# A change to a kernel

A Trainium2 kernel in raw Bass. Each change is traced through the code before it is run; then its result is given, and at the end why.

## The inputs

From the reference program:

~~~python
kernel_name = 'mk_adaln_d1_jaxref_r8_9651f8'
~~~

The reference program's inputs, by name, type and shape:

~~~text
L0_attn_x: float32 [16, 256, 128]
L0_attn_Wq: float32 [128, 128]
L0_attn_bq: float32 [128]
L0_attn_Wk: float32 [128, 128]
L0_attn_bk: float32 [128]
L0_attn_Wv: float32 [128, 128]
L0_attn_bv: float32 [128]
L0_attn_Wo: float32 [128, 128]
L0_attn_bo: float32 [128]
L0_attn_W1: float32 [128, 512]
L0_attn_b1: float32 [512]
L0_attn_W2: float32 [512, 128]
L0_attn_b2: float32 [128]
L0_attn_g1: float32 [128]
L0_attn_beta1: float32 [128]
L0_attn_g2: float32 [128]
L0_attn_beta2: float32 [128]
L0_ffn_W_r: float32 [128, 128]
L0_ffn_W_k: float32 [128, 128]
L0_ffn_W_v: float32 [128, 128]
L0_ffn_mu_r: float32 [128]
L0_ffn_mu_k: float32 [128]
L0_c: float32 [16, 128]
L0_wmod: float32 [128, 768]
~~~

## The kernel

This version passes the check below. Parts that the changes do not touch are left out, as marked.

~~~python
from contextlib import ExitStack
import numpy as np
import concourse.bass as bass
from concourse import mybir
F32 = mybir.dt.float32
BF16 = mybir.dt.bfloat16
ALU = mybir.AluOpType
ACT = mybir.ActivationFunctionType
S, L, D = 16, 256, 128
NC = L // 128
H, DH = 16, 8
FF = 4
# ... lines 13 to 17 left out
G1, BETA1, MU, B1, BQ, B2, G2, BETA2, BO, COLS = (S + i for i in (0, 1, 2, 4, 8, 9, 10, 11, 12, 15))
CA, CB, SAMCA, SB, MOVE, KEEP, FIRST, SHIFT, ROW, KINDS = 0, 1, 2, 3, 4, 6, 8, 10, 11, 12
G_ROW, GB_ROW, GATE_ROW = range(3)
R_W, K_W = range(2)
DIRECT = 2
BV_PARTS = ((2, 8), (8, 16))
GM_PARTS = ((0, 2), (2, 6), (6, 11), (11, 16))
LAST = S - 1
def build(nc, a, out, scratch):
    with ExitStack() as ctx:
# ... lines 28 to 31 left out
        banks = [ctx.enter_context(nc.psum_tensor(f"bank{i}", [128, 512], F32)) for i in range(8)]
        kqvo = sb("kqvo", [128, 4, D])
        wk, wq, wv, wo = (kqvo[:, i, :] for i in range(4))
        w12 = sb("w12", [128, 2, FF * 128])
        w1, w2 = w12[:, 0, :], w12[:, 1, :].rearrange("p (f d) -> p f d", f=FF)
        mix_w = sb("mix_w", [128, 3, D])
        wrT, wkT, wvT = (mix_w[:, i, :] for i in range(3))
        cols = sb("cols", [128, COLS])
# ... lines 40 to 45 left out
        ones3 = sb("ones3", [128, 128], BF16)
        bq_col = sb("bq_col", [128, 1])
        b1_cols = sb("b1_cols", [128, FF])
        beta1_b2 = sb("beta1_b2", [128, 1])
        neg1 = sb("neg1", [128, 1])
# ... lines 51 to 57 left out
        raw_mod = sb("raw_mod", [128, 4 * S])
        warm = sb("warm", [128, 128])
        mod_rows = sb("mod_rows", [S, 3, D])
        bv_rows = sb("bv_rows", [S, D])
# ... lines 62 to 66 left out
        bias_parts = sb("bias_parts", [128, D], BF16)
        x_all = sb("x_all", [128, S * NC, D])
        bv_row = sb("bv_row", [128, S, D])
        gm_rows = sb("gm_rows", [128, S, 3, D])
        n1 = [sb(f"n1_{p}", [128, NC, D]) for p in range(2)]
        hT = [sb(f"hT{p}", [128, L]) for p in range(2)]
        exp_k = sb("exp_k", [128, NC, D])
        k_sb = sb("k_sb", [128, NC, D])
        exp_q = sb("exp_q", [128, L])
        relu_q = sb("relu_q", [128, L])
        qT = sb("qT", [128, L])
        a_sb = sb("a_sb", [128, D])
        wv_mod = [sb(f"wv_mod{p}", [128, D]) for p in range(2)]
        wv_plus = [sb(f"wv_plus{p}", [128, D + H]) for p in range(2)]
        mean_r, shift_n1, one_pair = (sb(n, [128, NC]) for n in ("mean_r", "shift_n1", "one_pair"))
# ... lines 82 to 86 left out
        ny = sb("ny", [128, NC, D])
        x1T = sb("x1T", [128, L])
        hid = sb("hid", [128, FF, L])
# ... lines 90 to 109 left out
        NORMS = ("n1", "ny", "z", "n3", "end")
# ... lines 111 to 113 left out
        rstd = {n: sb(f"rstd_{n}", [128, NC]) for n in NORMS}
        x_in = [sem(f"x_in{i}") for i in range(4)]
        cols_loaded, kq_loaded = sem("cols_loaded"), sem("kq_loaded")
        wmod_loaded = [sem(f"wmod_loaded{i}") for i in range(2)]
        wvo_loaded, w12_loaded, mix_loaded = map(sem, ("wvo_loaded", "w12_loaded", "mix_loaded"))
# ... lines 119 to 123 left out
        const_pool, const_dve = sem("const_pool"), sem("const_dve")
        tanh_c_ok, silu_ok = sem("tanh_c_ok"), sem("silu_ok")
        warm_ok, gates_turned, rows_ok, raw_ok = map(sem, ("warm_ok", "gates_turned", "rows_ok", "raw_ok"))
        cols_mm, bv_mm, bias_mm, b1_mm = map(sem, ("cols_mm", "bv_mm", "bias_mm", "b1_mm"))
        bq_ok, b1_ok = sem("bq_ok"), sem("b1_ok")
        parts, cols_ok, bv_ok = sem("parts"), sem("cols_ok"), sem("bv_ok")
        gate_ok, shift_cols, pad_ok = sem("gate_ok"), sem("shift_cols"), sem("pad_ok")
        direct_mm, direct_ok = sem("direct_mm"), sem("direct_ok")
# ... lines 132 to 134 left out
        (hT_ok, x1T_ok, expk_ok, expq_ok, attT_ok, hida_ok, hidb_ok, keep_ok, a_ok, tanh_ok, reluk_ok, ksq_ok) = map(
            sem, ("hT_ok x1T_ok expk_ok expq_ok attT_ok hida_ok hidb_ok keep_ok a_ok tanh_ok reluk_ok "
                 "ksq_ok").split())
# ... lines 138 to 148 left out
        mean_ok, shift_n1_ok, xb_ok, wvg_ok, out_ok, wvp_ok = map(sem, "mean_ok shift_n1_ok xb_ok wvg_ok out_ok wvp_ok".split())
# ... lines 150 to 153 left out
        def chunked(bank):
            return bank[:, 0:NC * D].rearrange("p (c d) -> p c d", c=NC)
# ... lines 156 to 158 left out
        def live(s):
            return 0 <= s < S
        def draining(t):
            return t >= S
# ... lines 163 to 168 left out
        def hidden_bank(t):
            return banks[3] if draining(t) else banks[6]
        def need(eng, signal, count, most=S):
            count = min(count, most)
            if count > 0:
                eng.wait_ge(signal, count)
        block = ctx.enter_context(nc.Block())
        @block.sync
        def _(sp):
# ... lines 178 to 187 left out
            def load_bv(i):
                first, end = BV_PARTS[i]
                sp.dma_start(bv_row[:, first:end, :],
                             scratch["bv"][first:end, :].unsqueeze(0).broadcast_to([128, end - first, D])).then_inc(bv_in[i], 16)
            def load_gm(i):
                first, end = GM_PARTS[i]
# ... lines 194 to 217 left out
        def _(act):
            act.dma_start(cols[:, :], a["cols"]).then_inc(cols_loaded, 16)
            act.wait_ge(const_dve, 2)
            nc.scalar.activation(table_load[:, :], neg1[:, :], ACT.Tanh)
            act.dma_start(bias3[:, :], a["bk"].rearrange("(a d) -> a d", a=1).broadcast_to([3, D])).then_inc(bias_loaded, 16)
            act.wait_ge(cols_loaded, 16)
            nc.scalar.activation(tanh_c[:, :], cols[:, 0:S], ACT.Tanh, scale=0.5).then_inc(tanh_c_ok, 1)
            act.wait_ge(pad_ok, 1)
            act.dma_start(bv_pad[0:1, :], a["bv"].rearrange("(a d) -> a d", a=1)).then_inc(bv_loaded, 16)
            def take_n1(s):
                need(act, aks_mm, s - 1)
                need(act, shift_n1_ok, s + 1)
                if s < 5:
                    act.wait_ge(x_in[(0, 1, 2, 2, 3)[s]], 16)
                for c in range(NC):
                    last = nc.scalar.activation(n1[s % 2][:, c, :], x_all[:, NC * s + c, :], ACT.Identity,
                                                scale=rstd["n1"][:, c:c + 1], bias=shift_n1[:, c:c + 1])
# ... lines 235 to 243 stand in the diff
                need(act, attT_mm, s + 1)
                nc.scalar.activation(attT[:, :], banks[0][:, 0:L], ACT.Copy).then_inc(attT_ok, 1)
            def keep_first(s):
                nc.scalar.activation(keepT[:, :, 0:1], modT[:, FIRST:FIRST + 2, s:s + 1], ACT.Copy)
# ... lines 248 to 266 stand in the diff
                    if sc == 0:
                        act.wait_ge(shift_cols, 2)
                    keep_first(sc)
# ... lines 270 to 307 stand in the diff
                    need(act, reluk_ok, sc + 1)
                    nc.scalar.activation(ksqT[:, :], relu_k[:, :], ACT.Square).then_inc(ksq_ok, 1)
                    need(act, prod_ok, sc)
                    need(act, r_mm, sc + 1)
# ... lines 312 to 324 stand in the diff
                act.wait_ge(relu_signal, count)
                nc.scalar.activation(square[:, part], relu[:, part], ACT.Square).then_inc(signal, 1)
            s13, s14 = LAST - 2, LAST - 1
            whole, c0, c1 = slice(0, L), slice(0, 128), slice(128, L)
            act.wait_ge(x1T_mm, S)
            nc.scalar.activation(x1T[:, :], banks[7][:, 0:L], ACT.Identity, scale=cols[:, G1:G1 + 1],
                                 bias=beta1_b2[:, :]).then_inc(x1T_ok, 1)
            def hidden_of_last(f):
                act.wait_ge((w1a_mm, w1b_mm)[f // 2], S + f % 2)
                nc.scalar.activation(hid[:, f, :], banks[(7, 3, 0, 4)[f]][:, 0:L], ACT.Relu,
                                     bias=b1_cols[:, f:f + 1]).then_inc(hid_last, 1)
            def h2_of(s, tile, signal):
                act.wait_ge(h2T_mm, s + 1)
                nc.scalar.activation(tile[:, 1:1 + L], banks[2][:, 0:L], ACT.Identity, scale=mod_col(CB, s),
                                     bias=mod_col(SB, s)).then_inc(signal, 1)
# ... lines 340 to 344 left out
            for c in range(NC):
                last = nc.scalar.activation(n3[:, c, :], x2[s14 % 3][:, c, :], ACT.Identity, scale=rstd["n3"][:, c:c + 1],
                                            bias=shift_n3[:, c:c + 1])
# ... lines 348 to 354 left out
            def h2_of_last(c):
                act.wait_ge(h2T_last[c], 1)
                nc.scalar.activation(h2[1][:, 1 + c * 128:1 + (c + 1) * 128], banks[(7, 3)[c]][:, 0:128], ACT.Identity,
                                     scale=mod_col(CB, LAST), bias=mod_col(SB, LAST)).then_inc(h2_ok[1], 1)
# ... lines 359 to 361 left out
            def tanh_of_last(c):
                act.wait_ge(r_last[c], 1)
                nc.scalar.activation(tanh_last[:, c, :], banks[(4, 1)[c]][:, c * D:(c + 1) * D], ACT.Tanh,
                                     scale=0.5).then_inc(tanh_last_ok[c], 1)
# ... lines 366 to 380 left out
        def _(pool):
# ... lines 382 to 397 left out
            pool.wait_ge(const_dve, 5)
            def norm_scale(name, count):
                need(pool, mv_ok[name], count)
                nc.gpsimd.tensor_tensor(vare[name][:, :], mv[name][:, :, 1], eps[:, :], ALU.add).then_inc(vare_ok[name], 1)
# ... lines 402 to 404 left out
                nc.gpsimd.tensor_tensor(rstd[name][:, :], vare[name][:, :], power[:, :], ALU.pow).then_inc(rstd_ok[name], 1)
            def first_scale(s):
                norm_scale("n1", s + 1)
                need(pool, rstd_ok["n1"], s + 1)
                nc.gpsimd.tensor_tensor(mean_r[:, :], mv["n1"][:, :, 0], rstd["n1"][:, :], ALU.mult).then_inc(mean_ok, 1)
                need(pool, mean_ok, s + 1)
                need(pool, n1_ok, s)
                nc.gpsimd.tensor_tensor(shift_n1[:, :], one_pair[:, :], mean_r[:, :], ALU.subtract).then_inc(shift_n1_ok, 1)
            def plus_row(s):
                need(pool, wvm_ok, s - 1)
                need(pool, kv_mm, s - 1)
                if s == DIRECT:
                    pool.wait_ge(const_pool, 9)
# ... lines 418 to 424 stand in the diff
                pool.wait_ge(gate_ok, 1)
# ... lines 426 to 431 stand in the diff
                pool.wait_ge(cols_loaded, 16)
                nc.gpsimd.tensor_tensor(gate_cols[:, G_ROW:GB_ROW + 1, :], gates[:, 0:1, :].broadcast_to([128, 2, S]),
                                        cols[:, G2:G2 + 2].unsqueeze(2).broadcast_to([128, 2, S]), ALU.mult)
                nc.gpsimd.tensor_scalar(gate_cols[:, GATE_ROW, :], gates[:, 1, :], 0.5, None, ALU.mult).then_inc(gate_ok, 1)
            def gate_weights(s):
                need(pool, v_mm, s - 3)
                pool.wait_ge(gm_in[part_of(GM_PARTS, s)], 16)
                nc.gpsimd.tensor_tensor(gate_tile(s)[:, :], wvT, gm_rows[:, s, GATE_ROW, :], ALU.mult).then_inc(wvg_ok, 1)
            def x_plus_shift(s, tile):
                pool.wait_ge(gm_in[part_of(GM_PARTS, s)], 16)
                nc.gpsimd.tensor_tensor(tile[:, :, :], x_all[:, NC * s:NC * (s + 1), :],
                                        gm_rows[:, s, GB_ROW:GB_ROW + 1, :].broadcast_to([128, NC, D]),
                                        ALU.add).then_inc(xb_ok, 1)
            def take_out(s):
                need(pool, stored[s % 2], 16 * (s // 2), 16 * S)
                need(pool, prod_ok, s + 1)
# ... lines 448 to 453 stand in the diff
                    gate_columns()
                if live(t - 4) and t < S:
                    if sc == 0:
                        pool.wait_ge(mix_loaded, 16)
                    gate_weights(sc)
                if t == MIX_AT:
                    pool.wait_ge(mix_loaded, 16)
                    pool.wait_ge(cols_loaded, 16)
                    nc.gpsimd.tensor_tensor(mix_now[:, :, :], mix_w[:, 0:2, :],
                                            cols[:, MU:MU + 2].unsqueeze(2).broadcast_to([128, 2, D]),
                                            ALU.mult).then_inc(mixw_ok, 1)
# ... lines 465 to 469 left out
                y_first = t == S
# ... lines 471 to 500 left out
            first, second = slice(0, 1), slice(1, 2)
# ... lines 502 to 510 left out
        def _(dve):
# ... lines 512 to 521 left out
            def norm_stats(name, source):
                for c in range(NC):
                    ins = nc.vector.bn_stats(stats[name][:, c, :], source(c))
                ins.then_inc(stats_ok[name], 1)
            def norm_mv(name, count=None):
                if count is not None:
                    dve.wait_ge(const_dve, 1)
                    need(dve, stats_ok[name], count)
                for c in range(NC):
                    ins = nc.vector.bn_aggr(mv[name][:, c, :], stats[name][:, c, :])
                ins.then_inc(mv_ok[name], 1)
# ... lines 533 to 538 left out
            def x_chunk(t):
                return lambda c: x_all[:, NC * t + c, :]
# ... lines 541 to 552 left out
            nc.vector.tensor_tensor(bq_col[:, :], cols[:, BQ:BQ + 1], banks[6][:, 0:1], ALU.subtract).then_inc(bq_ok, 1)
            dve.wait_ge(bias_loaded, 16)
            nc.vector.scalar_tensor_tensor(bias_k[:, :], bias3[:, :], 1.0, banks[6][0:3, D:2 * D], ALU.add,
                                           ALU.subtract).then_inc(parts, 1)
            def bias_part(i):
                source = rest if i else bias_k
                dve.wait_ge(parts, 2 + 2 * i)
                nc.vector.tensor_copy(high[i][:, :], source[:, :]).then_inc(parts, 1)
                dve.wait_ge(parts, 3 + 2 * i)
                dest = bias_parts[0:3, :] if i else rest[:, :]
                nc.vector.scalar_tensor_tensor(dest, high[i][:, :], part_mask[:, i:i + 1], source[:, :], ALU.mult,
                                               ALU.add).then_inc(parts, 1)
            bias_part(0)
            dve.wait_ge(cols_mm, 1)
            nc.vector.tensor_scalar(modT[:, CA, :], banks[1][:, 0:S], 1.0, None, ALU.add).then_inc(cols_ok, 1)
            dve.wait_ge(cols_ok, 1)
            nc.vector.scalar_tensor_tensor(modT[:, SHIFT, :], banks[1][:, S:2 * S], cols[:, BO:BO + 1], modT[:, CA, :], ALU.add,
                                           ALU.subtract)
# ... lines 571 to 584 stand in the diff
                dve.wait_ge(cols_ok, 4)
                for i in range(2):
                    mu = cols[:, MU + i:MU + i + 1]
                    nc.vector.tensor_scalar(modT[:, FIRST + i, :], modT[:, SB, :], mu, None, ALU.mult)
# ... lines 589 to 614 left out
            def step_end(t):
                sd, sc = t - 2, t - 4
# ... lines 617 to 630 left out
            def mix_half(i, s):
                need(dve, (keep_ok, keepk_ok)[i], s + 1)
                nc.vector.scalar_tensor_tensor(mixT[:, i, :], banks[2][:, 0:L], modT[:, MOVE + i, s:s + 1],
                                               keepT[:, i, :], ALU.mult, ALU.add).then_inc((mix_ok, mixk_ok)[i], 1)
            def step(t):
                sa, sb_, sd, sp_, sc = t, t - 1, t - 2, t - 3, t - 4
# ... lines 637 to 641 left out
                def q_elu():
                    need(dve, expq_ok, sa + 1)
                    nc.vector.scalar_tensor_tensor(qT[:, :], exp_q[:, :], 1.0, relu_q[:, :], ALU.min,
                                                   ALU.add).then_inc(q_ok, 1)
                def attention():
                    need(dve, rden_ok, sb_ + 1)
                    for c in range(NC):
                        last = nc.vector.tensor_tensor(att[:, c, :].rearrange("p (h d) -> p h d", h=H),
                                                       u[:, c, 0:D].rearrange("p (h d) -> p h d", h=H),
                                                       rden[:, c, :].unsqueeze(2).broadcast_to([128, H, DH]), ALU.mult)
                    last.then_inc(att_ok, 1)
                y_first = t == S
# ... lines 654 to 668 stand in the diff
                    need(dve, den_ok, sb_ + 1)
                    nc.vector.reciprocal(rden[:, :, :], den[:, :, :]).then_inc(rden_ok, 1)
                if t == S:
                    attention()
                if draining(t):
# ... lines 674 to 677 left out
                if live(t - 1) and not draining(t):
                    attention()
                if live(t):
                    need(dve, expk_ok, sa + 1)
# ... lines 682 to 687 stand in the diff
                        y_stats()
                        norm_mv("ny", sb_ + 1)
                    middle(sp_)
                    if y_first:
# ... lines 692 to 700 stand in the diff
                if live(t - 3):
                    norm_mv("n3", sp_ + 1)
                if t < 3:
                    q_elu()
                if t == 0:
                    direct_weights(1)
# ... lines 707 to 713 stand in the diff
                if live(t - 1) and not y_first and t != 1:
                    norm_mv("ny", sb_ + 1)
                if t == S:
                    gated(sc)
                if live(t - 3) and not y_first:
                    take_n3(t)
                if live(t):
                    if t == 0:
                        dve.wait_ge(const_pool, 9)
# ... lines 723 to 728 stand in the diff
                    dve.wait_ge(b1_mm, 1)
                    nc.vector.tensor_tensor(b1_cols[:, :], cols[:, B1:B1 + FF], banks[6][:, 0:FF], ALU.subtract).then_inc(b1_ok, 1)
            steps(step)
# ... lines 732 to 737 left out
            def vare_of(name, part, count):
                dve.wait_ge(mv_ok[name], count)
                nc.vector.tensor_scalar(vare[name][:, part], mv[name][:, part, 1], EPS_LN, None, ALU.add).then_inc(vare_last, 1)
# ... lines 741 to 807 left out
        def _(pe):
            pe.wait_ge(warm_ok, 1)
            def keep_warm(count):
                for _ in range(count):
                    nc.tensor.matmul(banks[7][:, 0:128], warm[:, :], warm[:, :], start=True, stop=True)
            keep_warm(WARM)
            def modulation_columns(bank, chunks, first=0):
                for i, chunk in enumerate(chunks, first):
                    last = nc.tensor.matmul(bank[:, i * S:(i + 1) * S], wmod[:, chunk * D:(chunk + 1) * D], siluT[:, :],
                                            start=True, stop=True)
                return last
            pe.wait_ge(kq_loaded, 16)
            pe.wait_ge(cols_loaded, 16)
            nc.tensor.matmul(banks[6][:, 0:1], wq, cols[:, BO:BO + 1], start=True, stop=True)
            nc.tensor.matmul(banks[6][0:3, D:2 * D], cols[:, BO:BO + 3], wk, start=True, stop=True).then_inc(bias_mm, 1)
            keep_warm(1)
            pe.wait_ge(silu_ok, 2)
# ... lines 825 to 850 stand in the diff
            def direct_row(s):
                pe.wait_ge(cols_ok, 3)
                pe.wait_ge(wvo_loaded, 16)
                pe.wait_ge(bv_loaded, 16)
                dest = banks[2][:, s * D:(s + 1) * D]
                nc.tensor.matmul(dest, modT[:, ROW, s:s + 1].broadcast_to([128, 128]), wv, start=True, stop=False)
                nc.tensor.matmul(dest, part128[:, :], bv_pad[:, :], start=False, stop=True).then_inc(direct_mm, 1)
            def transpose_in(bank, tile, signal):
                for c in range(NC):
                    last = nc.tensor.transpose(bank[:, c * 128:(c + 1) * 128], tile[:, c, :], ident[:, :])
                last.then_inc(signal, 1)
            def residual_into(bank, tileT, c):
                return nc.tensor.matmul(bank[:, c * D:(c + 1) * D], tileT[:, c * 128:(c + 1) * 128], ident[:, :],
                                        start=(c == 0), stop=False, is_transpose=True)
            def feed_forward_out(f0, f1):
                for f in range(f0, f1):
                    for c in range(NC):
                        last = nc.tensor.matmul(banks[6][:, c * D:(c + 1) * D], hid[:, f, c * 128:(c + 1) * 128], w2[:, f, :],
                                                start=False, stop=(f == FF - 1 and c == NC - 1))
                return last
# ... lines 871 to 875 left out
            def attention_transposes(s):
                need(pe, att_ok, s + 1)
                need(pe, hT_ok, s + 2)
                need(pe, reluk_ok, s - 3)
                transpose_in(banks[0], att, attT_mm)
            def output_product(s):
# ... lines 882 to 888 stand in the diff
                                            start=False, stop=(c == NC - 1))
                last.then_inc(y_mm, 1)
            def attention_product(s):
                if live(s):
                    need(pe, kvs_ok, s + 1)
                    need(pe, q_ok, s + 1)
                    if s == LAST:
                        need(pe, ny_ok, s)
                    for c in range(NC):
                        last = nc.tensor.matmul(attention_bank(s)[:, c * (D + H):(c + 1) * (D + H)],
                                                qT[:, c * 128:(c + 1) * 128], kvs[:, :], start=True, stop=True)
                    last.then_inc(u_mm, 1)
            def mix_products(t):
                sc = t - 4
                if live(t - 4):
# ... lines 904 to 907 left out
                    nc.tensor.matmul(banks[0][:, 0:L], wkT, mixT[:, 1, :], start=True, stop=True).then_inc(kk_mm, 1)
                    need(pe, mix_ok, sc + 1)
                    need(pe, k_ok, sc + 5)
                    for c in range(NC):
# ... lines 912 to 940 stand in the diff
                    n3_transposes(t)
# ... lines 942 to 1018 stand in the diff
                    need(pe, q_ok, sc + 5)
                    need(pe, prod_ok, sc)
                    for c in range(NC):
# ... lines 1022 to 1036 stand in the diff
                return slice(c * 128, (c + 1) * 128)
            def hidden_of_last(f):
                return nc.tensor.matmul(banks[(7, 3, 0, 4)[f]][:, 0:L], w1[:, f * 128:(f + 1) * 128], x1T[:, :],
                                        start=True, stop=True)
            pe.wait_ge(x1T_ok, S)
            hidden_of_last(0).then_inc(w1a_mm, 1)
            pe.wait_ge(hidb_ok, LAST)
            hidden_of_last(1).then_inc(w1a_mm, 1)
            pe.wait_ge(reluk_ok, s13)
            hidden_of_last(2).then_inc(w1b_mm, 1)
            pe.wait_ge(tanh_ok, s13)
            hidden_of_last(3).then_inc(w1b_mm, 1)
            pe.wait_ge(z1_ok, LAST)
# ... lines 1050 to 1159 left out
~~~

## The check

Each version is built for the chip and then run in the instruction-level simulator with its race detector on. The run must end, and the outputs must be finite and agree with the reference within bounds. A version can fail by a data race, a semaphore race, a deadlock, NaN or inf, wrong values, a read of memory that it has not written, or a refusal by the build. The simulator fills memory that was never written with NaN and refuses most reads of bytes that still belong to an earlier tile.

## Change 1, to the kernel above

~~~diff
--- before.py
+++ after.py
@@ -235,9 +235,10 @@
                 last.then_inc(n1_ok, 1)
             take_n1(0)
             act.wait_ge(cols_ok, 2)
-            def raw_columns():
-                act.wait_ge(cols_mm, 2)
-                nc.scalar.activation(raw_mod[:, :], banks[1][:, 0:4 * S], ACT.Copy).then_inc(raw_ok, 1)
+            def raw_columns(i):
+                act.wait_ge(cols_mm, 2 + i)
+                part = slice((2 - 2 * i) * S, (4 - 2 * i) * S)
+                nc.scalar.activation(raw_mod[:, part], banks[1][:, part], ACT.Copy).then_inc(raw_ok, 1)
             def mod_col(kind, s):
                 return modT[:, kind, s:s + 1]
             def attention_turned(s):
@@ -248,19 +249,81 @@
             def keep(i, s):
                 nc.scalar.activation(keepT[:, i, 1:L], banks[2][:, 0:L - 1], ACT.Identity, scale=mod_col(KEEP + i, s),
                                      bias=mod_col(SB, s)).then_inc((keep_ok, keepk_ok)[i], 1)
+            def h_turned(s):
+                need(act, y_mm, s - 1)
+                need(act, hT_mm, s + 1)
+                nc.scalar.activation(hT[s % 2][:, :], banks[0][:, 0:L], ACT.Identity, scale=mod_col(CA, s),
+                                     bias=mod_col(SHIFT, s)).then_inc(hT_ok, 1)
+            def x1_turned(s):
+                need(act, x1T_mm, s + 1)
+                nc.scalar.activation(x1T[:, :], banks[7][:, 0:L], ACT.Identity, scale=cols[:, G1:G1 + 1],
+                                     bias=beta1_b2[:, :]).then_inc(x1T_ok, 1)
+            def k_exponent(s):
+                need(act, k_mm, s + 1)
+                nc.scalar.activation(exp_k[:, :, :], chunked(banks[4]), ACT.Exp, bias=neg1[:, :]).then_inc(expk_ok, 1)
+            def q_exponent(s):
+                need(act, q_ok, s)
+                need(act, q_mm, s + 1)
+                nc.scalar.activation(exp_q[:, :], banks[5][:, 0:L], ACT.Exp, bias=bq_col[:, :])
+            def q_relu():
+                nc.scalar.activation(relu_q[:, :], banks[5][:, 0:L], ACT.Relu, bias=bq_col[:, :]).then_inc(expq_ok, 1)
+            def hidden_out(s, f):
+                if f % 2 == 0:
+                    need(act, (w1a_mm, w1b_mm)[f // 2], s + 1)
+                bank = hidden_bank(s + 2) if f >= 2 else banks[7]
+                last = nc.scalar.activation(hid[:, f, :], bank[:, f % 2 * L:(f % 2 + 1) * L], ACT.Relu, bias=b1_cols[:, f:f + 1])
+                if f % 2:
+                    last.then_inc((hida_ok, hidb_ok)[f // 2], 1)
+            def state_out(s):
+                need(act, aks_mm, s + 1)
+                nc.scalar.activation(a_sb[:, :], banks[3][:, 0:D], ACT.Copy).then_inc(a_ok, 1)
+            def weights_of(s):
+                act.wait_ge(wvo_loaded, 16)
+                need(act, wvp_ok, s - 1 - DIRECT)
+                nc.scalar.activation(wv_mod[s % 2][:, :], wv, ACT.Copy, scale=mod_col(CA, s)).then_inc(wvm_ok, 1)
+            def first_steps():
+                h_turned(0)
+                k_exponent(0)
+                act.wait_ge(bq_ok, 1)
+                q_exponent(0)
+                q_relu()
+                state_out(0)
+                h_turned(1)
+                raw_columns(0)
+                act.wait_ge(bv_mm, 1)
+                nc.scalar.activation(bv_rows[:, :], banks[6][0:S, 2 * D:3 * D], ACT.Copy).then_inc(bv_ok, 1)
+                k_exponent(1)
+                q_exponent(1)
+                raw_columns(1)
+                q_relu()
+                attention_turned(0)
+                state_out(1)
+                take_n1(2)
+                weights_of(2)
+                act.wait_ge(gates_turned, 1)
+                nc.scalar.activation(mod_rows[:, :, :], banks[2][0:S, D:4 * D].rearrange("p (k d) -> p k d", k=3),
+                                     ACT.Copy).then_inc(rows_ok, 1)
+                h_turned(2)
+                k_exponent(2)
+                q_exponent(2)
+                x1_turned(0)
+                q_relu()
+                attention_turned(1)
+                state_out(2)
+                act.wait_ge(b1_ok, 1)
+                for f in range(FF):
+                    hidden_out(0, f)
+                take_n1(3)
+                weights_of(3)
             def step(t):
                 sa, sb_, sd, sc = t, t - 1, t - 2, t - 4
+                if t < 3:
+                    if t == 0:
+                        first_steps()
+                    return
                 if live(t):
-                    need(act, y_mm, sa - 1)
-                    need(act, hT_mm, sa + 1)
-                    nc.scalar.activation(hT[t % 2][:, :], banks[0][:, 0:L], ACT.Identity, scale=mod_col(CA, sa),
-                                         bias=mod_col(SHIFT, sa)).then_inc(hT_ok, 1)
-                if t == 1:
-                    raw_columns()
-                if live(t - 2):
-                    need(act, x1T_mm, sd + 1)
-                    nc.scalar.activation(x1T[:, :], banks[7][:, 0:L], ACT.Identity, scale=cols[:, G1:G1 + 1],
-                                         bias=beta1_b2[:, :]).then_inc(x1T_ok, 1)
+                    h_turned(sa)
+                x1_turned(sd)
                 if live(t - 4):
                     need(act, mix_ok, sc)
                     need(act, h2T_mm, sc + 1)
@@ -270,38 +333,17 @@
                     keep(R_W, sc)
                     keep(K_W, sc)
                 if live(t):
-                    need(act, k_mm, sa + 1)
-                    nc.scalar.activation(exp_k[:, :, :], chunked(banks[4]), ACT.Exp, bias=neg1[:, :]).then_inc(expk_ok, 1)
-                    if t == 0:
-                        act.wait_ge(bq_ok, 1)
-                    if t == 1:
-                        attention_turned(0)
-                    need(act, q_ok, sa)
-                    need(act, q_mm, sa + 1)
-                    nc.scalar.activation(exp_q[:, :], banks[5][:, 0:L], ACT.Exp, bias=bq_col[:, :])
-                    nc.scalar.activation(relu_q[:, :], banks[5][:, 0:L], ACT.Relu, bias=bq_col[:, :]).then_inc(expq_ok, 1)
-                if live(t - 2):
-                    if sd == 0:
-                        act.wait_ge(b1_ok, 1)
-                    need(act, w1a_mm, sd + 1)
-                    nc.scalar.activation(hid[:, 0, :], banks[7][:, 0:L], ACT.Relu, bias=b1_cols[:, 0:1])
-                if live(t - 1) and t != 1:
-                    attention_turned(sb_)
-                if live(t - 2):
-                    nc.scalar.activation(hid[:, 1, :], banks[7][:, L:2 * L], ACT.Relu, bias=b1_cols[:, 1:2]).then_inc(hida_ok, 1)
-                if live(t - 2):
-                    need(act, w1b_mm, sd + 1)
-                    for f in range(2, FF):
-                        last = nc.scalar.activation(hid[:, f, :], hidden_bank(t)[:, (f - 2) * L:(f - 1) * L], ACT.Relu,
-                                                    bias=b1_cols[:, f:f + 1])
-                    last.then_inc(hidb_ok, 1)
+                    k_exponent(sa)
+                    q_exponent(sa)
+                    q_relu()
+                hidden_out(sd, 0)
+                attention_turned(sb_)
+                for f in range(1, FF):
+                    hidden_out(sd, f)
                 if live(t):
-                    need(act, aks_mm, sa + 1)
-                    nc.scalar.activation(a_sb[:, :], banks[3][:, 0:D], ACT.Copy).then_inc(a_ok, 1)
-                if DIRECT <= t + 1 < S:
-                    act.wait_ge(wvo_loaded, 16)
-                    need(act, wvp_ok, sa - DIRECT)
-                    nc.scalar.activation(wv_mod[(t + 1) % 2][:, :], wv, ACT.Copy, scale=mod_col(CA, sa + 1)).then_inc(wvm_ok, 1)
+                    state_out(sa)
+                if live(t + 1):
+                    weights_of(t + 1)
                 if live(t - 4):
                     need(act, kk_mm, sc + 1)
                     nc.scalar.activation(relu_k[:, :], banks[0][:, 0:L], ACT.Relu).then_inc(reluk_ok, 1)
@@ -312,13 +354,6 @@
                     nc.scalar.activation(tanh_r[:, :, :], chunked(banks[4]), ACT.Tanh, scale=0.5).then_inc(tanh_ok, 1)
                 if live(t + 1):
                     take_n1(t + 1)
-                if t == 1:
-                    act.wait_ge(gates_turned, 1)
-                    nc.scalar.activation(mod_rows[:, :, :], banks[2][0:S, D:4 * D].rearrange("p (k d) -> p k d", k=3),
-                                         ACT.Copy).then_inc(rows_ok, 1)
-                if t == 0:
-                    act.wait_ge(bv_mm, 1)
-                    nc.scalar.activation(bv_rows[:, :], banks[6][0:S, 2 * D:3 * D], ACT.Copy).then_inc(bv_ok, 1)
             steps(step)
             def squared_relu(bank, relu, square, part, relu_signal, signal, count):
                 nc.scalar.activation(relu[:, part], bank[:, part], ACT.Relu).then_inc(relu_signal, 1)
@@ -418,7 +453,7 @@
                 pool.wait_ge(bv_in[part_of(BV_PARTS, s)], 16)
                 nc.gpsimd.tensor_tensor(wv_plus[s % 2][:, 0:D], wv_mod[s % 2][:, :], bv_row[:, s, :], ALU.add).then_inc(wvp_ok, 1)
             first_scale(0)
-            def gate_columns():
+            def gate_parts():
                 raw = raw_mod[:, 2 * S:4 * S].rearrange("p (k s) -> p k s", k=2)
                 pool.wait_ge(raw_ok, 1)
                 nc.gpsimd.tensor_scalar(gate_sign[:, :, :], raw, 0.0, 0.5, ALU.is_ge, ALU.subtract).then_inc(gate_ok, 1)
@@ -426,6 +461,7 @@
                 nc.gpsimd.tensor_tensor(gate_size[:, :, :], gate_sign[:, :, :], raw, ALU.mult).then_inc(gate_ok, 1)
                 pool.wait_ge(gate_ok, 2)
                 nc.gpsimd.tensor_scalar(gate_pos[:, :, :], gate_size[:, :, :], 0.125, 4.0, ALU.max, ALU.mult).then_inc(gate_ok, 1)
+            def gate_columns():
                 pool.wait_ge(gate_ok, 3)
                 nc.gpsimd.tensor_tensor(gates[:, :, :], gate_sign[:, :, :], gate_pos[:, :, :], ALU.mult).then_inc(gate_ok, 1)
                 pool.wait_ge(gate_ok, 4)
@@ -448,6 +484,8 @@
                 nc.gpsimd.tensor_tensor(out_sb[s % 2][:, :, :], x2[s % 3][:, :, :], prod[:, :, :], ALU.add).then_inc(out_ok, 1)
             def step(t):
                 sa, sb_, sd, sp_, sc = t, t - 1, t - 2, t - 3, t - 4
+                if t == 1:
+                    gate_parts()
                 if live(t + 1):
                     first_scale(sa + 1)
                 if t == 1:
@@ -571,14 +609,23 @@
             nc.vector.tensor_tensor(modT[:, SAMCA, :], banks[1][:, S:2 * S], modT[:, CA, :], ALU.subtract).then_inc(cols_ok, 1)
             dve.wait_ge(cols_ok, 2)
             nc.vector.tensor_scalar(modT[:, ROW, :], modT[:, SAMCA, :], 1.0 / 128, None, ALU.mult).then_inc(cols_ok, 1)
+            dve.wait_ge(x_in[1], 16)
+            norm_stats("n1", x_chunk(1))
+            dve.wait_ge(mean_ok, 1)
+            norm_mv("n1", 2)
             bias_part(1)
+            def second_n1(c):
+                if c == 0:
+                    dve.wait_ge(shift_n1_ok, 2)
+                return nc.vector.tensor_scalar(n1[1][:, c, :], x_all[:, NC + c, :], rstd["n1"][:, c:c + 1],
+                                               shift_n1[:, c:c + 1], ALU.mult, ALU.add)
             def direct_weights(s):
                 dve.wait_ge(direct_mm, DIRECT)
                 dve.wait_ge(wvo_loaded, 16)
                 nc.vector.scalar_tensor_tensor(wv_plus[s][:, 0:D], wv, modT[:, CA, s:s + 1], banks[2][:, s * D:(s + 1) * D],
                                                ALU.mult, ALU.add).then_inc(direct_ok, 1)
             def second_columns():
-                dve.wait_ge(raw_ok, 1)
+                dve.wait_ge(raw_ok, 2)
                 nc.vector.tensor_scalar(modT[:, CB, :], raw_mod[:, 0:S], 1.0, None, ALU.add)
                 nc.vector.tensor_copy(modT[:, SB, :], raw_mod[:, S:2 * S]).then_inc(cols_ok, 1)
             def shift_columns():
@@ -654,15 +701,20 @@
                 def y_stats():
                     need(dve, y_mm, sb_ + 1)
                     norm_stats("ny", lambda c: y[:, c, :])
-                if live(t + 1):
-                    if t in (0, 1, 3):
+                if t == 0:
+                    second_n1(0)
+                if live(t + 1) and t:
+                    if t in (1, 3):
                         dve.wait_ge(x_in[(1, 2, 2, 3)[t]], 16)
                     norm_stats("n1", x_chunk(t + 1))
                     need(dve, stats_ok["n1"], sa + 2)
+                    if t == 1:
+                        need(dve, mean_ok, sa + 1)
+                        norm_mv("n1")
                 if live(t - 1):
                     need(dve, u_mm, sb_ + 1)
                     nc.vector.tensor_scalar(den[:, :, :], u[:, :, D:D + H], EPS_ATTN, None, ALU.add).then_inc(den_ok, 1)
-                if live(t + 1):
+                if live(t + 1) and t > 1:
                     need(dve, mean_ok, sa + 1)
                     norm_mv("n1")
                 if live(t - 1):
@@ -682,6 +734,7 @@
                     nc.vector.scalar_tensor_tensor(k_sb[:, :, :], exp_k[:, :, :], 1.0, chunked(banks[4]), ALU.min,
                                                    ALU.max).then_inc(k_ok, 1)
                 if t == 0:
+                    second_n1(1).then_inc(n1_ok, 1)
                     direct_weights(0)
                 if live(t - 3):
                     if y_first:
@@ -692,9 +745,6 @@
                         normalise("ny", ny, lambda c: y[:, c, :], sb_ + 1, ny_ok)
                     need(dve, x2_ok, sp_ + 1)
                     norm_stats("n3", lambda c: x2_p[:, c, :])
-                if t == 1:
-                    y_stats()
-                    norm_mv("ny", 1)
                 if live(t - 4) and not draining(t):
                     mix_half(K_W, sc)
                     mix_half(R_W, sc)
@@ -707,7 +757,7 @@
                 if t == 2:
                     second_columns()
                     shift_columns()
-                if live(t - 1) and not y_first and t != 1:
+                if live(t - 1) and not y_first:
                     y_stats()
                 if live(t) and not (t < 3):
                     q_elu()
@@ -723,6 +773,8 @@
                     need(dve, kv_mm, sa + 1)
                     need(dve, u_mm, sa)
                     nc.vector.tensor_tensor(kvs[:, :], banks[3][:, 0:D + H], mask[:, :], ALU.mult).then_inc(kvs_ok, 1)
+                if t == 1:
+                    norm_mv("ny", 1)
                 if live(t - 1) and not y_first:
                     normalise("ny", ny, lambda c: y[:, c, :], sb_ + 1, ny_ok)
                 if t == 1:
@@ -825,26 +877,22 @@
             pe.wait_ge(wmod_loaded[0], 16)
             modulation_columns(banks[1], (1, 0)).then_inc(cols_mm, 1)
             keep_warm(WARM_N1)
-            def second_modulation(part):
+            def second_modulation(chunks, first):
                 pe.wait_ge(wmod_loaded[1], 16)
                 pe.wait_ge(cols_ok, 3)
-                if part == 0:
-                    modulation_columns(banks[1], (4, 3))
-                else:
-                    modulation_columns(banks[1], (2, 5), 2).then_inc(cols_mm, 1)
+                modulation_columns(banks[1], chunks, first).then_inc(cols_mm, 1)
             def turn_gates():
                 pe.wait_ge(gate_ok, 5)
                 pe.wait_ge(direct_ok, DIRECT)
                 for i in range(3):
                     last = nc.tensor.transpose(banks[2][0:S, (1 + i) * D:(2 + i) * D], gate_cols[:, i, :], ident[:, :])
                 last.then_inc(gates_turned, 1)
-            def hidden_bias():
-                pe.wait_ge(w12_loaded, 16)
-                pe.wait_ge(bv_ok, 1)
-                for f in range(FF):
+            def hidden_bias(f0, f1):
+                for f in range(f0, f1):
                     last = nc.tensor.matmul(banks[6][:, f:f + 1], w1[:, f * 128:(f + 1) * 128], cols[:, B2:B2 + 1],
                                             start=True, stop=True)
-                last.then_inc(b1_mm, 1)
+                if f1 == FF:
+                    last.then_inc(b1_mm, 1)
             def bv_product():
                 nc.tensor.matmul(banks[6][0:S, 2 * D:3 * D], modT[:, ROW, :], wv, start=True, stop=False)
                 nc.tensor.matmul(banks[6][0:S, 2 * D:3 * D], part128[:, 0:S], bv_pad[:, :], start=False, stop=True).then_inc(bv_mm, 1)
@@ -882,7 +930,7 @@
                 need(pe, attT_ok, s + 1)
                 need(pe, ny_ok, s)
                 if s == 0:
-                    pe.wait_ge(raw_ok, 1)
+                    pe.wait_ge(raw_ok, 2)
                 for c in range(NC):
                     residual_into(banks[1], hT[s % 2], c)
                     last = nc.tensor.matmul(banks[1][:, c * D:(c + 1) * D], attT[:, c * 128:(c + 1) * 128], wo,
@@ -912,29 +960,105 @@
                         last = nc.tensor.matmul(banks[4][:, c * D:(c + 1) * D], mixT[:, 0, c * 128:(c + 1) * 128], wrT,
                                                 start=True, stop=True)
                     last.then_inc(r_mm, 1)
+            def k_product(s):
+                need(pe, hT_ok, s + 1)
+                need(pe, k_ok, s)
+                need(pe, tanh_ok, s - 4)
+                nc.tensor.matmul(chunked(banks[4]), ones3[:, :], bias_parts[:, :].unsqueeze(1).broadcast_to([128, NC, D]),
+                                 start=True, stop=False)
+                for c in range(NC):
+                    last = nc.tensor.matmul(banks[4][:, c * D:(c + 1) * D], hT[s % 2][:, c * 128:(c + 1) * 128],
+                                            wk, start=False, stop=(c == NC - 1))
+                last.then_inc(k_mm, 1)
+            def q_product(s):
+                need(pe, q_ok, s)
+                need(pe, prod_ok, s - 4)
+                nc.tensor.matmul(banks[5][:, 0:L], wq, hT[s % 2][:, :], start=True, stop=True).then_inc(q_mm, 1)
+            def state_product(s):
+                need(pe, k_ok, s + 1)
+                need(pe, kvs_ok, s)
+                need(pe, att_ok, s)
+                for c in range(NC):
+                    last = nc.tensor.matmul(banks[3][:, 0:D], n1[s % 2][:, c, :], k_sb[:, c, :], start=(c == 0),
+                                            stop=(c == NC - 1))
+                last.then_inc(aks_mm, 1)
+            def value_of_state(s):
+                need(pe, a_ok, s + 1)
+                if s < DIRECT:
+                    pe.wait_ge(direct_ok, s + 1)
+                else:
+                    need(pe, wvp_ok, s - 1)
+                nc.tensor.matmul(banks[3][:, 0:D + H], a_sb[:, :], wv_plus[s % 2][:, :], start=True, stop=True).then_inc(kv_mm, 1)
+            def n1_transposes(s):
+                need(pe, n1_ok, s + 1)
+                need(pe, attT_ok, s - 1)
+                need(pe, reluk_ok, s - 4)
+                transpose_in(banks[0], n1[s % 2], hT_mm)
+            def ny_transposes(s):
+                need(pe, ny_ok, s + 1)
+                need(pe, hida_ok, s)
+                transpose_in(banks[7], ny, x1T_mm)
+            def hidden_product(s, f):
+                bank = hidden_bank(s + 2) if f >= 2 else banks[7]
+                return nc.tensor.matmul(bank[:, f % 2 * L:(f % 2 + 1) * L], w1[:, f * 128:(f + 1) * 128], x1T[:, :],
+                                        start=True, stop=True)
+            def first_steps():
+                pe.wait_ge(const_pool, 4)
+                n1_transposes(0)
+                direct_row(0)
+                direct_row(1)
+                pe.wait_ge(parts, 6)
+                pe.wait_ge(const_dve, 7)
+                k_product(0)
+                q_product(0)
+                bv_product()
+                state_product(0)
+                n1_transposes(1)
+                second_modulation((2, 5), 2)
+                value_of_state(0)
+                k_product(1)
+                attention_product(0)
+                q_product(1)
+                pe.wait_ge(raw_ok, 1)
+                second_modulation((4, 3), 0)
+                pe.wait_ge(w12_loaded, 16)
+                pe.wait_ge(bv_ok, 1)
+                hidden_bias(0, 2)
+                attention_transposes(0)
+                state_product(1)
+                output_product(0)
+                value_of_state(1)
+                turn_gates()
+                n1_transposes(2)
+                attention_product(1)
+                hidden_bias(2, FF)
+                k_product(2)
+                q_product(2)
+                attention_transposes(1)
+                ny_transposes(0)
+                state_product(2)
+                need(pe, x1T_ok, 1)
+                hidden_product(0, 0)
+                hidden_product(0, 1).then_inc(w1a_mm, 1)
+                pe.wait_ge(b1_ok, 1)
+                hidden_product(0, 2)
+                hidden_product(0, 3).then_inc(w1b_mm, 1)
+                output_product(1)
+                value_of_state(2)
+                need(pe, hidb_ok, 1)
+                for c in range(NC):
+                    residual_into(banks[6], x1T, c)
+                feed_forward_out(0, FF).then_inc(z_mm, 1)
             def step(t):
                 sa, sb_, sd, sc = t, t - 1, t - 2, t - 4
-                def hidden_product(f):
-                    bank = hidden_bank(t) if f >= 2 else banks[7]
-                    return nc.tensor.matmul(bank[:, f % 2 * L:(f % 2 + 1) * L], w1[:, f * 128:(f + 1) * 128], x1T[:, :],
-                                            start=True, stop=True)
+                if t < 3:
+                    if t == 0:
+                        first_steps()
+                    return
                 if live(t):
-                    need(pe, n1_ok, sa + 1)
-                    need(pe, attT_ok, sa - 1)
-                    need(pe, reluk_ok, sa - 4)
-                    if t == 0:
-                        pe.wait_ge(const_pool, 4)
-                    transpose_in(banks[0], n1[t % 2], hT_mm)
+                    n1_transposes(sa)
                     attention_product(sb_)
-                    if t == 0:
-                        direct_row(0)
-                        direct_row(1)
-                        pe.wait_ge(parts, 6)
-                        pe.wait_ge(const_dve, 7)
-                if live(t - 2):
-                    need(pe, ny_ok, sd + 1)
-                    need(pe, hida_ok, sd)
-                    transpose_in(banks[7], ny, x1T_mm)
+                ny_transposes(sd)
                 if live(t - 4):
                     if sc == 0:
                         pe.wait_ge(rows_ok, 1)
@@ -942,77 +1066,33 @@
                 if draining(t):
                     attention_product(sb_)
                 if live(t):
-                    need(pe, hT_ok, sa + 1)
-                    need(pe, k_ok, sa)
-                    need(pe, tanh_ok, sa - 4)
-                    nc.tensor.matmul(chunked(banks[4]), ones3[:, :], bias_parts[:, :].unsqueeze(1).broadcast_to([128, NC, D]),
-                                     start=True, stop=False)
-                    for c in range(NC):
-                        last = nc.tensor.matmul(banks[4][:, c * D:(c + 1) * D], hT[t % 2][:, c * 128:(c + 1) * 128],
-                                                wk, start=False, stop=(c == NC - 1))
-                    last.then_inc(k_mm, 1)
-                    if t == 1:
-                        attention_transposes(0)
-                    need(pe, q_ok, sa)
-                    need(pe, prod_ok, sa - 4)
-                    nc.tensor.matmul(banks[5][:, 0:L], wq, hT[t % 2][:, :], start=True, stop=True).then_inc(q_mm, 1)
-                    if t == 0:
-                        bv_product()
-                    if t == 1:
-                        output_product(0)
-                if live(t - 2):
-                    need(pe, x1T_ok, sd + 1)
-                    hidden_product(0)
-                    hidden_product(1).then_inc(w1a_mm, 1)
-                    if sd == 0:
-                        pe.wait_ge(b1_ok, 1)
-                    if draining(t):
-                        need(pe, kvs_ok, S)
-                        need(pe, hidb_ok, sd)
-                    else:
-                        need(pe, z1_ok, sd)
-                    hidden_product(2)
-                if live(t - 1) and t != 1:
-                    attention_transposes(sb_)
-                if live(t - 2):
-                    hidden_product(3).then_inc(w1b_mm, 1)
+                    k_product(sa)
+                    q_product(sa)
+                need(pe, x1T_ok, sd + 1)
+                hidden_product(sd, 0)
+                hidden_product(sd, 1).then_inc(w1a_mm, 1)
+                if draining(t):
+                    need(pe, kvs_ok, S)
+                    need(pe, hidb_ok, sd)
+                else:
+                    need(pe, z1_ok, sd)
+                hidden_product(sd, 2)
+                attention_transposes(sb_)
+                hidden_product(sd, 3).then_inc(w1b_mm, 1)
                 if live(t):
-                    need(pe, k_ok, sa + 1)
-                    need(pe, kvs_ok, sa)
-                    need(pe, att_ok, sa)
-                    for c in range(NC):
-                        last = nc.tensor.matmul(banks[3][:, 0:D], n1[t % 2][:, c, :], k_sb[:, c, :], start=(c == 0),
-                                                stop=(c == NC - 1))
-                    last.then_inc(aks_mm, 1)
-                    if t == 0:
-                        second_modulation(0)
-                    if t == 1:
-                        hidden_bias()
-                if live(t - 1) and t != 1:
-                    output_product(sb_)
+                    state_product(sa)
+                output_product(sb_)
                 mix_products(t)
-                if live(t - 2):
-                    if draining(t):
-                        need(pe, z1_ok, sd)
-                        need(pe, hida_ok, sd + 1)
-                    else:
-                        need(pe, hidb_ok, sd + 1)
-                    for c in range(NC):
-                        residual_into(banks[6], x1T, c)
+                if draining(t):
+                    need(pe, z1_ok, sd)
+                    need(pe, hida_ok, sd + 1)
+                else:
+                    need(pe, hidb_ok, sd + 1)
+                for c in range(NC):
+                    residual_into(banks[6], x1T, c)
                 if live(t):
-                    need(pe, a_ok, sa + 1)
-                    if t < DIRECT:
-                        pe.wait_ge(direct_ok, t + 1)
-                    else:
-                        need(pe, wvp_ok, sa - 1)
-                    nc.tensor.matmul(banks[3][:, 0:D + H], a_sb[:, :], wv_plus[t % 2][:, :], start=True, stop=True).then_inc(kv_mm, 1)
-                if t == 0:
-                    second_modulation(1)
-                    keep_warm(1)
-                if t == 1:
-                    turn_gates()
-                if live(t - 2):
-                    feed_forward_out(0, 2)
+                    value_of_state(sa)
+                feed_forward_out(0, 2)
                 if live(t - 4):
                     need(pe, ksq_ok, sc + 1)
                     need(pe, wvg_ok, sc + 1)
@@ -1022,15 +1102,14 @@
                         last = nc.tensor.matmul(banks[5][:, c * D:(c + 1) * D], ksqT[:, c * 128:(c + 1) * 128], gate_tile(sc)[:, :],
                                                 start=True, stop=True)
                     last.then_inc(v_mm, 1)
-                if live(t - 2):
-                    if draining(t):
-                        need(pe, hidb_ok, sd + 1)
-                        feed_forward_out(2, 3)
-                        pe.wait_ge(ny_ok, S)
-                        transpose_in(banks[7], ny, x1T_mm)
-                        feed_forward_out(3, FF).then_inc(z_mm, 1)
-                    else:
-                        feed_forward_out(2, FF).then_inc(z_mm, 1)
+                if draining(t):
+                    need(pe, hidb_ok, sd + 1)
+                    feed_forward_out(2, 3)
+                    pe.wait_ge(ny_ok, S)
+                    transpose_in(banks[7], ny, x1T_mm)
+                    feed_forward_out(3, FF).then_inc(z_mm, 1)
+                else:
+                    feed_forward_out(2, FF).then_inc(z_mm, 1)
             steps(step)
             s13, s14 = LAST - 2, LAST - 1
             def tokens(c):
~~~

### Trace

1. Hunks in order.
 - ACT: `raw_columns(i)` splits the `raw_mod` copy from bank 1 into columns 2S:4S, then 0:2S. Helpers are named, and `first_steps()` replaces steps 0 to 2. `take_n1(1)` is gone from ACT, and the `step` guards shrink.
 - Pool: `gate_parts` is split from `gate_columns` and placed before `first_scale(2)`.
 - DVE: stats and mv of sample 1 come before `bias_part(1)`. `second_n1` writes `n1[1]` and increments `n1_ok`. `second_columns` waits `raw_ok` 2. The `n1` mv at t=1 moves ahead of `den`. At t=1 `y_stats` and `norm_mv("ny", 1)` move later.
 - PE: `second_modulation(chunks, first)` increments `cols_mm` each time, `hidden_bias` is split, `first_steps()` is unrolled, and `raw_ok` 2 precedes the first y.

2. Modulation split. PE issues `second_modulation((2, 5), 2)`, which writes bank 1 columns 2S:4S and makes `cols_mm` 2. `raw_columns(0)` waits 2 and copies slice(2S, 4S), giving `raw_ok` 1. PE waits `raw_ok` 1 before `second_modulation((4, 3), 0)`, so no PE write meets the ACT read in bank 1. `raw_columns(1)` waits 3, copies 0:2S and gives `raw_ok` 2. The chunk-to-column mapping is unchanged. Pool's `gate_parts` reads only 2S:4S after 1, and DVE reads 0:2S after 2. DVE's own bank 1 reads precede `cols_ok` 3, which PE awaits. `output_product(0)` overwrites bank 1 only after `raw_ok` 2.

3. Can two engines incrementing `n1_ok` make a semaphore race? ACT gives 1. Pool's `first_scale(1)` has `need(pool, n1_ok, s)` with s=1 before `shift_n1_ok` 2, and DVE waits `shift_n1_ok` 2 before `second_n1(0)`; its increment is 2. Pool needs `n1_ok` 2 before `shift_n1_ok` 3, and ACT `take_n1(2)` needs that. The increments form one chain 1, 2, 3.

4. Data of `second_n1`. Sample 1 in `x_all` is covered by `dve.wait_ge(x_in[1], 16)` before the stats. `rstd["n1"]` and `shift_n1` for sample 1 are finished at `shift_n1_ok` 2. Does Pool overwrite `rstd` for sample 2 too soon? That pow needs `mv_ok` 3, which DVE produces in step 1, after `second_n1(1)` in its own queue; the guard lines inside `norm_scale` are left out. For `rstd` of sample 1 against ACT's `n1[0]`, the old code had only `mean_ok` 1 before that mv as well, so the earlier mv adds no missing edge visible here. The operands are fp32 SBUF with two fp32 pointer scalars, legal for VectorE.

5. mv reuse. `norm_mv("n1", 2)` follows `mean_ok` 1, Pool's last read of `mv` for sample 0. At t=1 `need(dve, mean_ok, sa + 1)` is 2 and stats need 3. At t=2 the wait is `mean_ok` 3. Could the early `mean_ok` wait block DVE? It needs Pool past `const_dve` 5 and `mv_ok` 1. The DVE constant increments and first mv are in left-out lines, so only the printed waits can be judged; they show no cycle.

6. Walk of PE's start.
 - `n1_transposes(0)` needs `n1_ok` 1; the direct rows need `cols_ok` 3; then `parts` 6.
 - `k_product(0)` needs `hT_ok` 1. `state_product(0)` needs `k_ok` 1, from DVE after `expk_ok` 1.
 - DVE then issues `second_n1(1)`, giving `n1_ok` 2, which frees `n1_transposes(1)`. Bank 0 was released by `hT_ok` 1.
 - `value_of_state(0)` needs `a_ok` 1 (`state_out(0)`) and `direct_ok` 1 (`direct_weights(0)`).
 - `k_product(1)` needs `hT_ok` 2; ACT issues `h_turned(1)` right after `state_out(0)`.
 - `attention_product(0)` needs `kvs_ok` 1 and `q_ok` 1, both at the end of DVE step 0. Then `q_product(1)`, `raw_ok` 1, `bv_ok` 1.

7. Second sample.
 - ACT reaches `raw_columns(1)` before `q_relu()`. It needs `cols_mm` 3, which PE reaches without `expq_ok` 2. No cycle.
 - `attention_transposes(0)` needs `att_ok` 1, from `u_mm` 1. `state_product(1)` needs `k_ok` 2.
 - `output_product(0)` needs `attT_ok` 1; ACT gets there after `q_relu`.
 - DVE at t=1 runs `q_elu`, then `y_stats` (`y_mm` 1), then kvs (`kv_mm` 2). PE makes y before `value_of_state(1)`, the same order.
 - `turn_gates` needs `gate_ok` 5. Pool runs `gate_parts` (3), `first_scale(2)`, then `gate_columns`. `first_scale(2)` needs `n1_ok` 2 and `mv_ok` 3; DVE produces that mv before its `u_mm` wait.
 - ACT `take_n1(2)` precedes `weights_of(2)`, the reverse of before. Pool's `first_scale(2)` opens step 1; where `plus_row(2)` is called is left out, and a call in step 0 would matter.

8. Third sample.
 - DVE waits `b1_mm` 1 at the end of step 1. PE's `hidden_bias(2, FF)` needs only `n1_ok` 3, `kvs_ok` 2 and `q_ok` 2 before it.
 - `k_product(2)` needs `hT_ok` 3, which ACT gives after `gates_turned`.
 - `attention_transposes(1)` needs `att_ok` 2, early in DVE step 2. `ny_transposes(0)` needs `ny_ok` 1. ACT runs `x1_turned(0)` before `q_relu` and `attention_turned(1)`; PE has issued both transpose groups by then.
 - The hidden products follow `x1T_ok` 1 and `b1_ok`. `value_of_state(2)` needs `wvp_ok` 1. The final `hidb_ok` 1 depends on ACT's `hidden_out`, not on later PE work.

9. Single buffers that rely on PE order. The Trainium skill's TensorE page states that matmuls start and complete in program order.
 - `k_sb`: `state_product(s)` precedes `k_product(s+1)` for s=0, 1, 2.
 - `qT`: `attention_product(0)` precedes `q_product(1)`, and `attention_product(1)` precedes `q_product(2)`.
 - `att`: `attention_transposes(0)` precedes `attention_product(1)`. `attT`: `output_product(0)` precedes `attention_transposes(1)`.
 - `a_sb`: `value_of_state(s)` precedes `state_product(s+1)`. `hT[0]`: `h_turned(2)` needs `y_mm` 1.

10. Banks. Could the early bias product meet ACT's `bv_rows` read in bank 6? `pe.wait_ge(bv_ok, 1)` stands before `hidden_bias(0, 2)`. Its split groups do not accumulate, and `b1_ok` stands before hidden product 2 reuses bank 6. Bank 3: `state_product(s)` waits `kvs_ok` s and `att_ok` s. Bank 2: `turn_gates` waits `direct_ok` 2, and mix transposes still wait `rows_ok`. Bank 7 hidden writes follow `x1T_ok` 1.

11. Later steps. At t=3, `hidden_product(1, 2)` waits `z1_ok` 1 and step 2 ended with `z_mm` 1. At a middle t=8 the sequence of waits is as before. Does dropping the `live(t - 2)` guard run past the end? The tail itself turns sample 15, so the steps printed fit t up to S=16, where sd=14 and sb_=15 are live; the range is left out. `weights_of(3)` waits `wvp_ok` 0, the old value.

12. One order is new for DMA: ACT now needs `wmod_loaded[1]` before it gives `bv_ok`. The SP order is left out; only a weight load queued behind a wait on `bv_ok` would stall.

13. The riskiest new access is DVE's write of `n1[1]` with Pool's scalars and the shared `n1_ok`. `dve.wait_ge(shift_n1_ok, 2)` closes it together with Pool's `need(pool, n1_ok, s)`. No printed line gives a cycle or an unordered pair, so the forecast is a pass; the remaining doubt is a deadlock through left-out lines.

Verdict before the run: it passes the check (chance of passing: 85 in 100).

### Result

The version passed the check. It also gave the right result on a Trainium2 chip.

## Why change 1 passed

A near version failed with a data race:

~~~text
PsumBankConflict: PSUM bank conflict (core 0): PE WRITE(bank1) and the earlier Activation READ(bank1) both use PSUM bank 1, partitions 0-31, and nothing orders them: the earlier instruction is Activation instruction #14 and engine PE is only synchronized with Activation instructions through #13.
Prior Instruction I-138 : ACT Activation wait:S[cols_mm]>=2 out=[dt.float32@raw_mod_set+32:[[64, 128], [1, 32]]] in=[dt.float32@bank1_set+32:[[512, 128], [1, 32]], 0, 1, 0] func=ActivationFunctionType.Copy  update:S[raw_ok]++1
[cut]
~~~

From that version to this one:

~~~diff
--- before.py
+++ after.py
@@ -931,5 +931,5 @@
                 need(pe, ny_ok, s)
                 if s == 0:
-                    pe.wait_ge(raw_ok, 1)
+                    pe.wait_ge(raw_ok, 2)
                 for c in range(NC):
                     residual_into(banks[1], hT[s % 2], c)
@@ -1020,4 +1020,5 @@
                 attention_product(0)
                 q_product(1)
+                pe.wait_ge(raw_ok, 1)
                 second_modulation((4, 3), 0)
                 pe.wait_ge(w12_loaded, 16)
~~~

The easiest place to break is PSUM bank 1, now written and read in two halves. PE writes columns 32:64 with `second_modulation((2, 5), 2)`, ACT copies them in `raw_columns(0)`, and PE then writes columns 0:32 of the same bank with `second_modulation((4, 3), 0)`. The columns are disjoint, but the Trainium skill's PSUM page makes the hazard bank × quadrant, so a PE write beside an ACT read still collides. `pe.wait_ge(raw_ok, 1)` orders them. The second copy waits `cols_mm` 3, and `output_product(0)` waits `raw_ok` 2 before it reuses the bank.

The near version lacked the first wait and had 1 in the second. Its message names I-138, with `cols_mm>=2` and elements 32 to 63 of bank 1, which is `raw_columns(0)`, and says PE was ordered only through Activation #13. The PE instruction is not named. It is likely the first matmul of `second_modulation((4, 3), 0)`: a write after `raw_ok` 1 would already be ordered with #14, and `k_product(1)` had synchronised PE with `h_turned(1)`, the ACT instruction just before. The kernel before the change finished all four column groups before one `cols_mm` increment and one copy. A version with only the second wait left at 1 was not run.

The trace in hindsight. The forecast was right. Step 2 decided it: it closes both bank 1 reads with `raw_ok` 1 and 2. Step 13 calls the `n1[1]` write the riskiest access, while the near version broke in bank 1; that is a ranking, and steps 3 and 4 do close `n1[1]`. Step 8 is false in "needs only `n1_ok` 3, `kvs_ok` 2 and `q_ok` 2": `turn_gates` also waits `gate_ok` 5 and `direct_ok` 2 ahead of it, and `n1_transposes(2)` waits `attT_ok` 1. None of these closes a cycle. Step 7 is false in "Pool's `first_scale(2)` opens step 1": `gate_parts()` stands before it and waits `raw_ok` 1, as the same step says earlier; `raw_columns(0)` gives that before `take_n1(2)`, so no cycle follows. Steps 4, 5, 7, 11 and 12 rest partly on left-out lines (the `norm_scale` guards, DVE constants, the `plus_row(2)` call, the step range, the SP order). The pass settles the deadlock doubts of steps 5, 7 and 12.

To carry over. When one PSUM bank's fill and copy are split into halves, and one half may be copied before the other is written in the same quadrants, check that the later PE write waits for that copy, despite disjoint columns, and that the wait before the bank's reuse covers every copy.
